# Residual ReLU of a linear layer over x, its mean, and conditioning

A Trainium2 kernel in raw Bass, and a series of changes to it. Each change is traced through the code, then its result is given.

The kernel splits `x` into eight groups of 512 rows, turns each group with vector transposes through `ps_xt`, and splits the values into high and low parts `xh` and `xl`, which the tensor engine multiplies with `w1h` and `w1l` into the four banks of `ps_y`. The per-batch bias comes from the sums in `xsum`: `mean_terms` builds `w2x` on the vector engine, `mean_bias` sums it over the partitions into `ps_mean`, and `sum_bias` adds the conditioning row and transposes the result into `bias`. The scalar engine evacuates PSUM and applies the bias and the ReLU, the vector engine turns the result back, and GpSimd adds it to `x` in `xa` before the stores. The first and last groups take row-layout paths of their own. All order between engines, and most order between dependent instructions of one engine, comes from counted semaphores such as `xl_ready`, `y_ready`, `y_free`, `w2x_step`, `mean_done` and `bias_ready`.

## The reference

~~~python
import numpy as np
import jax
import jax.numpy as jnp
def _softmax(x, axis=-1):
    return jax.nn.softmax(x, axis=axis)
def _gelu(x):
    return jax.nn.gelu(x, approximate=True)
def _silu(x):
    return jax.nn.silu(x)
def _sigmoid(x):
    return jax.nn.sigmoid(x)
def _layernorm(x, axis=-1, eps=1e-05):
    m = jnp.mean(x, axis=axis, keepdims=True)
    v = jnp.var(x, axis=axis, keepdims=True)
    return (x - m) / jnp.sqrt(v + eps)
def _scatter_add(tgt, idx, src, axis=0):
    return tgt.at[idx].add(src)
def _segment_sum(src, seg, n):
    return jax.ops.segment_sum(src, seg, n)
kernel_name = 'mk_cond_resid_d1_seqx_r2_4806c4'
def setup_inputs(seed: int=0):
    np.random.seed(seed)
    _w = jnp.asarray
    def _rec_inputs():
        import jax
        import jax.numpy as jnp
        _rk = jax.random.key(seed)
        x = 0.000341 + 1 * jax.random.normal(jax.random.fold_in(_rk, 1), (4, 1024, 512), jnp.float32)
        _lenS = 1024 - jax.random.randint(jax.random.fold_in(_rk, 7), (4,), 0, max(1, 1024 // 4) + 1, jnp.int32)
        _lenS2 = 1024 - jax.random.randint(jax.random.fold_in(_rk, 8), (4,), 0, max(1, 1024 // 4) + 1, jnp.int32)
        cond_512 = -0.003599 + 1.01223 * jax.random.normal(jax.random.fold_in(_rk, 11), (4, 256), jnp.float32)
        return (x, cond_512)
    x, cond_512 = _rec_inputs()
    def _L0_cond_setup():
        import jax, jax.numpy as jnp
        import numpy as np
        B, L, D = (8, 1024, 512)
        key = jax.random.key(seed)
        k0, k1, k2, k3 = jax.random.split(key, 4)
        hidden0 = jax.random.normal(k0, (B, D // 2), dtype=jnp.float32)
        hidden1 = jax.random.normal(k1, (B, D // 2), dtype=jnp.float32)
        x = jax.random.normal(k2, (B, L, D), dtype=jnp.float32)
        W = jax.random.normal(k3, (3 * D, D), dtype=jnp.float32) * (1.0 / np.sqrt(3 * D))
        b = jnp.zeros((D,), dtype=jnp.float32)
        return {'hidden0': hidden0, 'hidden1': hidden1, 'x': x, 'W': W, 'b': b}
    _L0_cond_all = _L0_cond_setup()
    _L0_cond_in = {k: v for k, v in _L0_cond_all.items() if k in ('W', 'b')}
    del _L0_cond_all
    return {'x': x, 'cond_512': cond_512, 'L0_cond_W': _L0_cond_in['W'], 'L0_cond_b': _L0_cond_in['b']}
def reference(x, cond_512, L0_cond_W, L0_cond_b):
    import jax
    import jax.numpy as jnp
    def _L0_cond_ref(hidden0, hidden1, x, W, b):
        import jax, jax.numpy as jnp
        import numpy as np
        B, L, D = (8, 1024, 512)
        hidden = jnp.concatenate([hidden0, hidden1], axis=-1)
        x_mean = jnp.mean(x, axis=1, keepdims=True)
        ones_L = jnp.ones((1, L, 1), dtype=x.dtype)
        fused = jnp.concatenate([x, x_mean * ones_L, hidden[:, None, :] * ones_L], axis=-1)
        relation = jax.nn.relu(jnp.einsum('bld,do->blo', fused, W) + b)
        return relation
    x = x + _L0_cond_ref(cond_512, cond_512, x, L0_cond_W, L0_cond_b)
    return x
_drawn_inputs = setup_inputs
def setup_inputs(seed=0):
    import zlib
    import numpy as np
    out = dict(_drawn_inputs(seed))
    spreads = {'L0_cond_b': (0.0, 0.1)}
    factors = {}
    for name, (base, spread) in spreads.items():
        noise = np.random.default_rng([zlib.crc32(name.encode()), seed]).standard_normal(out[name].shape)
        drawn = base * np.exp(spread * noise) if base else spread * noise
        out[name] = jnp.asarray(drawn.astype(out[name].dtype))
    for name, factor in factors.items():
        out[name] = (out[name] * factor).astype(out[name].dtype)
    return out
~~~

## The kernel

This version passes the check below.

~~~python
from contextlib import ExitStack
import concourse.bass as bass
from concourse import mybir
F32 = mybir.dt.float32
F32R = mybir.dt.float32r
BF16 = mybir.dt.bfloat16
ALU = mybir.AluOpType
ACT = mybir.ActivationFunctionType
P = 128
Q = 32
NQ = P // Q
ORDER = (0, 2, 1, 3)
LOW, HIGH = (0, 1), (2, 3)
NL = 512
HL = NL // 2
LB = NL // Q
XT_BANKS = 2
Y_BANKS = 4
SLOTS = 4
RELU_RING = 8
BACK_RING = 4
WARM = 10
def build(nc, x, cond, w, bvec, out):
    B, L, D = x.shape
    C = cond.shape[1]
    NK = D // P
    H = L // NL
    G = B * H
    CK = C // P
    LAST = G - 1
    assert D == NK * P and D == NQ * NK * Q and H == 2 and w.shape == (3 * D, D) and 2 * C == D
    assert B == 4 and NK % XT_BANKS == 0 and NK == Y_BANKS == BACK_RING and RELU_RING == H * NK
    PARTS = ((0, P), (P, P), (2 * P, 2 * P))
    FIRST = ((0, 0), (0, 1), (0, 2), (1, 0), (1, 1), (0, 3), (1, 2), (1, 3)) + tuple((2, k) for k in range(NK))
    pieces = [(0, *PARTS[part], k) for part, k in FIRST]
    pieces += [(g, 0, NL, k) for g in range(1, G) for k in range(NK)]
    def pieces_to(g):
        return 0 if isinstance(g, int) and g == 0 else NK * g + NK * (len(PARTS) - 1)
    tiles = [(g, t) for g in range(1, LAST) for t in range(NK)]
    SAVED = NK + 2
    X_FROM, X_BEHIND = 1, 4
    def has_x_step(n, shift=0):
        return 0 <= n - X_FROM - shift < NK * (G - SLOTS)
    BIAS_FROM, RELU_FROM, X0_FROM = 4, 9, 9
    xv = x.rearrange("b (h lb lm) (j e) -> (b h) j lm lb e", h=H, lm=Q, j=NQ)
    ov = out.rearrange("b (h lb lm) (j e) -> (b h) j lm lb e", h=H, lm=Q, j=NQ)
    NR = NL // P
    x_rows = x.rearrange("b (h r p) o -> (b h) p r o", h=H, p=P)
    out_rows = out.rearrange("b (h r p) o -> (b h) p r o", h=H, p=P)
    wv = w[0:2 * D, :].rearrange("(s j k m) o -> s j m k o", s=2, j=NQ, m=Q)
    w3v = w[2 * D:3 * D, :].rearrange("(r p k) o -> r p k o", r=2, k=CK)
    cv = cond.rearrange("b (j e) -> j b e", j=NQ)
    bias_line = nc.dram_tensor("bias_line", [2, D], F32).ap()
    DVE_T = NK // 2
    W1_COUNT = [16 * 2] + [16] * (NK - 1)
    def by_tile(rows):
        return rows.rearrange("p (j t m) -> p t j m", j=NQ, t=NK)
    def as_tiles(rows):
        return rows.rearrange("p t (j m) -> p t j m", j=NQ)
    with ExitStack() as ctx:
        def sb(name, shape, dt=F32):
            return ctx.enter_context(nc.sbuf_tensor(name, shape, dt))
        def psum(name, shape):
            return ctx.enter_context(nc.psum_tensor(name, shape, F32))
        def sem(name):
            return ctx.enter_context(nc.semaphore(name))
        xa = sb("xa", [P, G, LB, P])
        w1 = sb("w1", [P, NK, D])
        w2 = sb("w2", [P, NK, D])
        w3 = sb("w3", [P, 2, CK, D])
        w2x = sb("w2x", [P, D])
        ones = sb("ones", [P, Q])
        w1h = sb("w1h", [P, NK, NK, P], F32R)
        w1l = sb("w1l", [P, NK, NK, P], F32R)
        xh = sb("xh", [P, SLOTS, NK, NL], F32R)
        xl = sb("xl", [P, SLOTS, NK, NL], F32R)
        relu_t = sb("relu_t", [P, RELU_RING, NL])
        back = sb("back", [P, BACK_RING, LB, Q])
        cond_c = sb("cond_c", [P, Q, CK])
        cond_t = sb("cond_t", [P, CK, Q])
        b_row = sb("b_row", [P, P])
        xsum = sb("xsum", [P, G + len(PARTS) - 1, NK])
        bsum = sb("bsum", [P, NK])
        last_bias = sb("last_bias", [P, D])
        two_rows = sb("two_rows", [P, P])
        two_rows_r = sb("two_rows_r", [P, P], F32R)
        last_hl = sb("last_hl", [P, D // 2], F32R)
        const_row = sb("const_row", [P, P])
        bias_row = sb("bias_row", [P, 2, P])
        bias = sb("bias", [P, B, NK, Q])
        warm = sb("warm", [P, NL], BF16)
        act_warm = sb("act_warm", [P, 1])
        ps_xt = psum("ps_xt", [P, XT_BANKS, NL])
        ps_y = psum("ps_y", [P, Y_BANKS, NL])
        ps_const = psum("ps_const", [P, NL])
        ps_mean = psum("ps_mean", [P, NL])
        x0_landed = [sem(f"x0_landed{h}") for h in range(len(PARTS))]
        x_landed = [sem(f"x_landed{g}") for g in range(G)]
        w1_landed = [sem(f"w1_landed{k}") for k in range(NK)]
        w2_landed, w3_landed = sem("w2_landed"), sem("w3_landed")
        cond_landed, b_landed = sem("cond_landed"), sem("b_landed")
        stored = sem("stored")
        warm_zeroed, cond_zeroed, ones_set = sem("warm_zeroed"), sem("cond_zeroed"), sem("ones_set")
        w1h_ready, w1h_rest_ready, w1l_ready = sem("w1h_ready"), sem("w1h_rest_ready"), sem("w1l_ready")
        cond_spread, const_summed, const_ready = sem("cond_spread"), sem("const_summed"), sem("const_ready")
        parts_summed, bsum_ready = sem("parts_summed"), sem("bsum_ready")
        w2x_step = sem("w2x_step")
        mean_done, bias_summed, bias_ready = sem("mean_done"), sem("bias_summed"), sem("bias_ready")
        xt_ready, xh_ready, xl_ready = sem("xt_ready"), sem("xh_ready"), sem("xl_ready")
        y_ready, y_free, relu_done = sem("y_ready"), sem("y_free"), sem("relu_done")
        turned_back, added = sem("turned_back"), sem("added")
        last_x_landed = sem("last_x_landed")
        bias_stored, last_bias_landed = sem("bias_stored"), sem("last_bias_landed")
        first_x_landed, first_biased = sem("first_x_landed"), sem("first_biased")
        first_relu_done, first_added = sem("first_relu_done"), sem("first_added")
        last_biased, last_added = sem("last_biased"), sem("last_added")
        rows_zeroed, rows_set, rows_ready = sem("rows_zeroed"), sem("rows_set"), sem("rows_ready")
        last_hi_ready, last_hl_ready = sem("last_hi_ready"), sem("last_hl_ready")
        def load_x0(eng, part, quadrants):
            l, nl = PARTS[part]
            lbs = slice(l // Q, (l + nl) // Q)
            for j in quadrants:
                eng.dma_start(xa[Q * j:Q * j + Q, 0, lbs], xv[0, j, :, lbs]).then_inc(x0_landed[part], 16)
        def load_x(eng, g, quadrants):
            for j in quadrants:
                eng.dma_start(xa[Q * j:Q * j + Q, g], xv[g, j]).then_inc(x_landed[g], 16)
        def load_w1(eng, k, first, end):
            eng.dma_start(w1[Q * first:Q * end, k], wv[0, first:end, :, k]).then_inc(w1_landed[k], 16)
        def load_w2(eng, k):
            eng.dma_start(w2[:, k], wv[1, :, :, k]).then_inc(w2_landed, 16)
        first_y = w1
        first_x = xa[:, 0].rearrange("p lb e -> p (lb e)").rearrange("p (r o) -> p r o", r=NR)
        last_x = w3[:].rearrange("p r k o -> p (r k) o")
        def store_last(eng, r, cols, added_steps):
            eng.wait_ge(last_added, added_steps)
            eng.dma_start(out_rows[LAST, :, r, cols], last_x[:, r, cols]).then_inc(stored, 16)
        block = ctx.enter_context(nc.Block())
        @block.sync
        def _(sp):
            load_x0(sp, 0, LOW)
            load_w1(sp, 0, 0, NQ // 2)
            load_x0(sp, 1, LOW)
            for k in range(1, NK):
                load_w1(sp, k, 0, NQ)
            load_x0(sp, 2, ORDER)
            load_x(sp, 1, ORDER)
            sp.wait_ge(cond_zeroed, 1)
            for j in range(NQ):
                sp.dma_start(cond_c[Q * j:Q * j + B], cv[j].rearrange("b (m k) -> b m k", k=CK)).then_inc(cond_landed, 16)
            load_x(sp, 2, ORDER)
            for k in range(NK):
                load_w2(sp, k)
            for j in range(NQ):
                sp.dma_start(b_row[Q * j:Q * j + Q], bvec[P * j:P * j + P].partition_broadcast(Q)).then_inc(b_landed, 16)
            load_x(sp, 3, ORDER)
            for r in range(2):
                sp.dma_start(w3[:, r], w3v[r]).then_inc(w3_landed, 16)
            load_x(sp, 4, ORDER)
            load_x(sp, 5, ORDER)
            sp.wait_ge(bias_summed, 1)
            for j in range(NQ):
                sp.dma_start(bias_line[0, P * j:P * j + P], bias_row[Q * j, 0]).then_inc(bias_stored, 16)
            load_x(sp, 6, ORDER)
            sp.wait_ge(bias_stored, 16 * NQ)
            sp.dma_start(last_bias[:], bias_line[0].partition_broadcast(P)).then_inc(last_bias_landed, 16)
            load_x(sp, 7, ORDER)
            sp.wait_ge(xt_ready, pieces_to(1))
            for r in range(NR):
                sp.dma_start(first_x[:, r], x_rows[0, :, r]).then_inc(first_x_landed, 16)
            sp.wait_ge(const_summed, 1)
            for r in range(NR):
                sp.dma_start(last_x[:, r], x_rows[LAST, :, r]).then_inc(last_x_landed, 16)
            for g in range(1, LAST):
                if g == LAST - 2:
                    sp.wait_ge(bias_summed, B)
                    for j in range(NQ):
                        sp.dma_start(bias_line[1, P * j:P * j + P], bias_row[Q * j + B - 1, 1]).then_inc(bias_stored, 16)
                    sp.wait_ge(bias_stored, 16 * 2 * NQ)
                    sp.wait_ge(first_biased, NR)
                    sp.dma_start(last_bias[:], bias_line[1].partition_broadcast(P)).then_inc(last_bias_landed, 16)
                sp.wait_ge(added, NK * g)
                for j in ORDER:
                    sp.dma_start(ov[g, j], xa[Q * j:Q * j + Q, g]).then_inc(stored, 16)
                if g == LAST - 4:
                    for r in range(NR):
                        sp.wait_ge(first_added, r + 1)
                        sp.dma_start(out_rows[0, :, r], first_x[:, r]).then_inc(stored, 16)
            for r in range(NR - 1):
                store_last(sp, r, slice(0, D), r + 1)
            store_last(sp, NR - 1, slice(D // 2, D), NR + 1)
            sp.wait_ge(stored, 16 * (NR + NQ * (LAST - 1) + NR + 1))
        @block.gpsimd
        def _(pool):
            nc.gpsimd.memset(cond_c[:], 0.0).then_inc(cond_zeroed, 1)
            for k in range(NK):
                pool.wait_ge(w1h_ready, k + 1)
                pool.wait_ge(w1h_rest_ready, k + 1)
                nc.gpsimd.tensor_tensor(as_tiles(w1l[:, k]), by_tile(w1[:, k]), as_tiles(w1h[:, k]),
                                        ALU.subtract).then_inc(w1l_ready, 1)
            def residual(g, t, n):
                pool.wait_ge(turned_back, n)
                rows = xa[:, g, :, Q * t:Q * t + Q]
                nc.gpsimd.tensor_tensor(rows, rows, back[:, t], ALU.add).then_inc(added, 1)
            for n, (g, t) in enumerate(tiles):
                residual(g, t, n + 1)
                r = n - BIAS_FROM
                if 0 <= r < NR:
                    pool.wait_ge(y_free, r + 1)
                    pool.wait_ge(last_bias_landed, 16)
                    nc.gpsimd.tensor_tensor(first_y[:, r], first_y[:, r], last_bias[:], ALU.add).then_inc(first_biased, 1)
                r = n - X0_FROM
                if 0 <= r < NR:
                    pool.wait_ge(first_relu_done, r + 1)
                    pool.wait_ge(first_x_landed, 16 * NR)
                    nc.gpsimd.tensor_tensor(first_x[:, r], first_x[:, r], first_y[:, r], ALU.add).then_inc(first_added, 1)
        @block.scalar
        def _(act):
            load_x0(act, 0, HIGH)
            act.wait_ge(ones_set, 1)
            nc.scalar.activation(act_warm[:], ones[:, 0:1], ACT.Relu)
            load_w1(act, 0, NQ // 2, NQ)
            load_x0(act, 1, HIGH)
            def w1_high(k):
                act.wait_ge(w1_landed[k], W1_COUNT[k])
                nc.scalar.activation(as_tiles(w1h[:, k])[:, 0:DVE_T], by_tile(w1[:, k])[:, 0:DVE_T], ACT.Copy).then_inc(w1h_ready, 1)
            def x_high(n):
                g, l, nl, k = pieces[n]
                part = g + len(PARTS) - 1 if g else min(l // P, len(PARTS) - 1)
                act.wait_ge(xt_ready, n + 1)
                nc.scalar.activation(xh[:, g % SLOTS, k, l:l + nl], ps_xt[:, n % XT_BANKS, 0:nl], ACT.Copy,
                                     accum_out=xsum[:, part, k:k + 1]).then_inc(xh_ready, 1)
            def save_first(r):
                act.wait_ge(y_ready, r + 1)
                act.wait_ge(w1l_ready, r + 1)
                nc.scalar.activation(first_y[:, r].rearrange("p (j t m) -> p t j m", j=NQ, t=NK),
                                     ps_y[:, r].rearrange("p (t j m) -> p t j m", t=NK, j=NQ), ACT.Copy).then_inc(y_free, 1)
            def save(n):
                act.wait_ge(y_ready, NK + n + 1)
                nc.scalar.activation(relu_t[:, n], ps_y[:, tiles[n][1]], ACT.Copy).then_inc(y_free, 1)
            def relu(n):
                g, t = tiles[n]
                products, slot = ps_y[:, t], n % RELU_RING
                if n < SAVED:
                    act.wait_ge(y_free, NK + n + 1)
                    products = relu_t[:, slot]
                else:
                    act.wait_ge(y_ready, NK + n + 1)
                    if n >= RELU_RING:
                        act.wait_ge(turned_back, n + 1 - RELU_RING)
                if n == 0 or (g % H == 0 and t == 0):
                    act.wait_ge(bias_ready, g // H + 1)
                nc.scalar.activation(relu_t[:, slot], products, ACT.Relu,
                                     bias=bias[:, g // H, t, g // H:g // H + 1]).then_inc(relu_done if n < SAVED else y_free, 1)
            x_high(0)
            w1_high(0)
            for n in range(1, 5):
                x_high(n)
            w1_high(1)
            x_high(5)
            x_high(6)
            w1_high(2)
            x_high(7)
            w1_high(3)
            x_high(8)
            x_high(9)
            save_first(0)
            x_high(10)
            save_first(1)
            x_high(11)
            n_x = pieces_to(1)
            x_high(n_x)
            x_high(n_x + 1)
            save_first(2)
            save_first(3)
            x_high(n_x + 2)
            x_high(n_x + 3)
            n_x = pieces_to(H)
            x_high(n_x)
            x_high(n_x + 1)
            save(0)
            save(1)
            x_high(n_x + 2)
            x_high(n_x + 3)
            save(2)
            save(3)
            n_x = pieces_to(H + 1)
            x_high(n_x)
            x_high(n_x + 1)
            save(4)
            x_high(n_x + 2)
            x_high(n_x + 3)
            save(5)
            n_x = pieces_to(SLOTS)
            assert SAVED == 6
            for n in range(len(tiles)):
                relu(n)
                if has_x_step(n, X_BEHIND - X_FROM):
                    x_high(n_x)
                    n_x += 1
                r = n - RELU_FROM
                if 0 <= r < NR:
                    act.wait_ge(first_biased, r + 1)
                    nc.scalar.activation(first_y[:, r], first_y[:, r], ACT.Relu).then_inc(first_relu_done, 1)
            act.wait_ge(rows_set, 2)
            nc.scalar.activation(two_rows_r[:], two_rows[:], ACT.Copy).then_inc(rows_ready, 1)
            act.wait_ge(last_bias_landed, 16 * 2)
            nc.scalar.activation(last_hl[:], last_bias[:, D // 2:D], ACT.Copy).then_inc(last_hi_ready, 1)
            store_last(act, NR - 1, slice(0, D // 2), NR)
        @block.vector
        def _(dve):
            def turn_x(n):
                g, l, nl, k = pieces[n]
                if k == 0:
                    if g == 0:
                        dve.wait_ge(x0_landed[min(l // P, len(PARTS) - 1)], 16 * NQ)
                    else:
                        dve.wait_ge(x_landed[g], 16 * NQ)
                if n >= XT_BANKS:
                    dve.wait_ge(xl_ready, n + 1 - XT_BANKS)
                nc.vector.transpose(ps_xt[:, n % XT_BANKS, 0:nl],
                                    xa[:, g, l // Q:(l + nl) // Q, Q * k:Q * k + Q]).then_inc(xt_ready, 1)
            def x_low(n):
                g, l, nl, k = pieces[n]
                dve.wait_ge(xh_ready, n + 1)
                nc.vector.tensor_tensor(xl[:, g % SLOTS, k, l:l + nl], ps_xt[:, n % XT_BANKS, 0:nl],
                                        xh[:, g % SLOTS, k, l:l + nl], ALU.subtract).then_inc(xl_ready, 1)
            def turn_back(n):
                if n < SAVED:
                    dve.wait_ge(relu_done, n + 1)
                else:
                    dve.wait_ge(y_free, NK + n + 1)
                if n >= BACK_RING:
                    dve.wait_ge(added, n + 1 - BACK_RING)
                nc.vector.transpose(back[:, n % BACK_RING], relu_t[:, n % RELU_RING].rearrange("p (lb om) -> p lb om", om=Q)
                                    ).then_inc(turned_back, 1)
            def mean_terms(b):
                if b == 0:
                    for part in range(1, len(PARTS)):
                        if part > 1:
                            dve.wait_ge(parts_summed, part - 1)
                        nc.vector.tensor_tensor(xsum[:, part], xsum[:, part - 1], xsum[:, part], ALU.add).then_inc(parts_summed, 1)
                    dve.wait_ge(w2_landed, 16 * NK)
                    dve.wait_ge(parts_summed, len(PARTS) - 1)
                else:
                    dve.wait_ge(mean_done, b)
                    dve.wait_ge(w2x_step, NK * b)
                first = H * b + len(PARTS) - 1
                nc.vector.tensor_tensor(bsum[:], xsum[:, first], xsum[:, first + 1], ALU.add).then_inc(bsum_ready, 1)
                dve.wait_ge(bsum_ready, b + 1)
                nc.vector.tensor_scalar(w2x[:], w2[:, 0], bsum[:, 0:1], None, ALU.mult).then_inc(w2x_step, 1)
                for k in range(1, NK):
                    dve.wait_ge(w2x_step, NK * b + k)
                    nc.vector.scalar_tensor_tensor(out=w2x[:], in0=w2[:, k], scalar=bsum[:, k:k + 1], in1=w2x[:],
                                                   op0=ALU.mult, op1=ALU.add).then_inc(w2x_step, 1)
            def last_rows(step, r, y, cols):
                biased = relu_t[:, r, cols]
                dve.wait_ge(y_ready, NK * LAST + step)
                nc.vector.tensor_tensor(biased, y, last_bias[:, cols], ALU.add).then_inc(last_biased, 1)
                dve.wait_ge(last_biased, step)
                nc.vector.scalar_tensor_tensor(out=last_x[:, r, cols], in0=biased, scalar=0.0, in1=last_x[:, r, cols],
                                               op0=ALU.max, op1=ALU.add).then_inc(last_added, 1)
            def sum_bias(b):
                dve.wait_ge(mean_done, b + 1)
                row = bias_row[:, min(b, 1)]
                nc.vector.scalar_tensor_tensor(out=row, in0=ps_mean[:, 0:P], scalar=1.0 / L, in1=const_row[:],
                                               op0=ALU.mult, op1=ALU.add).then_inc(bias_summed, 1)
                dve.wait_ge(bias_summed, b + 1)
                nc.vector.transpose(bias[:, b], row.rearrange("p (t b) -> p t b", b=Q)).then_inc(bias_ready, 1)
            def turn_and_split(first, end):
                for n in range(first, end):
                    early = n + 1 < end and pieces[n + 1][3] > 0
                    if early:
                        turn_x(n + 1)
                    x_low(n)
                    if n + 1 < end and not early:
                        turn_x(n + 1)
            nc.vector.memset(warm[:], 0.0).then_inc(warm_zeroed, 1)
            nc.vector.memset(ones[:], 1.0).then_inc(ones_set, 1)
            nc.vector.memset(two_rows[:], 0.0).then_inc(rows_zeroed, 1)
            dve.wait_ge(rows_zeroed, 1)
            for p in (0, P // 2):
                nc.vector.memset(two_rows[p:p + 1], 1.0).then_inc(rows_set, 1)
            def w1_rest(k):
                dve.wait_ge(w1_landed[k], W1_COUNT[k])
                nc.vector.tensor_copy(as_tiles(w1h[:, k])[:, DVE_T:NK], by_tile(w1[:, k])[:, DVE_T:NK]).then_inc(w1h_rest_ready, 1)
            turn_x(0)
            turn_x(1)
            w1_rest(0)
            x_low(0)
            turn_x(2)
            x_low(1)
            turn_x(3)
            x_low(2)
            turn_x(4)
            x_low(3)
            w1_rest(1)
            turn_x(5)
            x_low(4)
            turn_x(6)
            x_low(5)
            turn_x(7)
            w1_rest(2)
            x_low(6)
            w1_rest(3)
            x_low(7)
            turn_x(8)
            turn_and_split(8, pieces_to(1))
            turn_x(pieces_to(1))
            turn_and_split(pieces_to(1), pieces_to(H))
            dve.wait_ge(cond_landed, 16 * NQ)
            nc.vector.transpose(cond_t[:], cond_c[:].rearrange("p m k -> p k m")).then_inc(cond_spread, 1)
            turn_x(pieces_to(H))
            turn_and_split(pieces_to(H), pieces_to(H + 1))
            mean_terms(0)
            n_x = pieces_to(H + 1)
            turn_x(n_x)
            turn_and_split(n_x, n_x + NK)
            dve.wait_ge(const_summed, 1)
            dve.wait_ge(b_landed, 16 * NQ)
            nc.vector.tensor_tensor(const_row[:], ps_const[:, 0:P], b_row[:], ALU.add).then_inc(const_ready, 1)
            dve.wait_ge(const_ready, 1)
            sum_bias(0)
            mean_terms(1)
            n_x = pieces_to(SLOTS)
            for n in range(len(tiles)):
                if n == 1:
                    sum_bias(1)
                elif n == X_FROM + 2 * NK:
                    sum_bias(2)
                elif n == X_FROM + 4 * NK + 1:
                    sum_bias(3)
                turn_back(n)
                if has_x_step(n):
                    k = (n - X_FROM) % NK
                    if k == 0:
                        turn_x(n_x)
                    if k < NK - 1:
                        turn_x(n_x + 1)
                    x_low(n_x)
                    n_x += 1
                    if pieces_to(SLOTS + H) == n_x:
                        mean_terms(2)
                    elif pieces_to(SLOTS + 2 * H) == n_x:
                        mean_terms(3)
            dve.wait_ge(last_bias_landed, 16 * 2)
            dve.wait_ge(last_x_landed, 16 * NR)
            for r in range(NR - 1):
                if r == NR - 2:
                    low = slice(P // 2, P)
                    dve.wait_ge(last_hi_ready, 1)
                    nc.vector.tensor_tensor(last_hl[low], last_bias[low, D // 2:D], last_hl[low], ALU.subtract).then_inc(last_hl_ready, 1)
                last_rows(r + 1, r, ps_y[:, r].rearrange("p (t j m) -> p j t m", t=NK, j=NQ), slice(0, D))
            last_rows(NR, NR - 1, ps_y[:, NR - 1, 0:D // 2], slice(0, D // 2))
            dve.wait_ge(y_ready, NK * LAST + NR + 1)
            rest = last_x[:, NR - 1, D // 2:D]
            nc.vector.scalar_tensor_tensor(out=rest, in0=ps_y[:, 0, 0:D // 2], scalar=0.0, in1=rest,
                                           op0=ALU.max, op1=ALU.add).then_inc(last_added, 1)
        @block.tensor
        def _(pe):
            pe.wait_ge(warm_zeroed, 1)
            for _n in range(WARM):
                nc.tensor.matmul(ps_mean[:], warm[:, 0:P], warm[:], start=True, stop=True)
            def mm(t, ls, lhs, rhs, start=False, stop=False):
                return nc.tensor.matmul(ps_y[:, t, ls], lhs, rhs, start=start, stop=stop, skip_group_check=True)
            def product(slot, k, t, ls=slice(0, NL)):
                mm(t, ls, w1h[:, k, t], xh[:, slot, k, ls], start=(k == 0))
                mm(t, ls, w1h[:, k, t], xl[:, slot, k, ls])
                return mm(t, ls, w1l[:, k, t], xh[:, slot, k, ls], stop=(k == NK - 1))
            def tile(g, slot, t):
                for k in range(NK):
                    if t == 0:
                        pe.wait_ge(xl_ready, pieces_to(g) + k + 1)
                    last = product(slot, k, t)
                last.then_inc(y_ready, 1)
            def mean_bias(b):
                pe.wait_ge(w2x_step, NK * b + NK)
                for j in range(NQ):
                    last = nc.tensor.matmul(ps_mean[Q * j:Q * j + Q, 0:P], ones[:, 0:Q], w2x[:, P * j:P * j + P], start=True, stop=True)
                last.then_inc(mean_done, 1)
            def first_rows(k, r, x, w, start=False, stop=False):
                return nc.tensor.matmul(ps_y[:, r], x[:, 0, k, P * r:P * r + P], w[:, k], start=start, stop=stop, skip_group_check=True)
            def first_low(k, stop=False):
                pe.wait_ge(w1l_ready, k + 1)
                for r in (0, 1):
                    last = first_rows(k, r, xh, w1l, stop=stop)
                    if stop:
                        last.then_inc(y_ready, 1)
            for k in range(NK):
                pe.wait_ge(w1h_ready, k + 1)
                pe.wait_ge(w1h_rest_ready, k + 1)
                for r in (0, 1):
                    piece = FIRST.index((r, k))
                    pe.wait_ge(xh_ready, piece + 1)
                    first_rows(k, r, xh, w1h, start=(k == 0))
                    pe.wait_ge(xl_ready, piece + 1)
                    first_rows(k, r, xl, w1h)
                if k == 0:
                    first_low(0)
                elif k > 1:
                    first_low(k - 1)
            first_low(NK - 1, stop=True)
            for k in range(NK):
                piece = FIRST.index((2, k))
                pe.wait_ge(xh_ready, piece + 1)
                if k == NK - 1:
                    pe.wait_ge(xl_ready, piece + 1)
                    for r in (2, 3):
                        first_rows(k, r, xh, w1h)
                        first_rows(k, r, xl, w1h)
                        first_rows(k, r, xh, w1l, stop=True).then_inc(y_ready, 1)
                    break
                for r in (2, 3):
                    first_rows(k, r, xh, w1h, start=(k == 0))
                pe.wait_ge(xl_ready, piece + 1)
                for r in (2, 3):
                    first_rows(k, r, xl, w1h)
                    first_rows(k, r, xh, w1l)
            pe.wait_ge(y_free, 2)
            for k in range(NK):
                pe.wait_ge(xl_ready, pieces_to(1) + k + 1)
                for t in (0, 1):
                    last = product(1, k, t)
                    if k == NK - 1:
                        last.then_inc(y_ready, 1)
            for t in (2, 3):
                pe.wait_ge(y_free, t + 1)
                tile(1, 1, t)
            def const_product():
                pe.wait_ge(cond_spread, 1)
                pe.wait_ge(w3_landed, 16 * 2)
                for r in range(2):
                    for k in range(CK):
                        for j in range(NQ):
                            last = nc.tensor.matmul(ps_const[Q * j:Q * j + Q, 0:P], cond_t[:, k], w3[:, r, k, P * j:P * j + P],
                                                    start=(r == 0 and k == 0), stop=(r == 1 and k == CK - 1))
                last.then_inc(const_summed, 1)
            for t in range(NK):
                pe.wait_ge(y_free, NK + t + 1)
                for k in range(NK):
                    if t == 0:
                        pe.wait_ge(xl_ready, pieces_to(H) + k + 1)
                    elif t == 2 and k == NK // 2:
                        const_product()
                        mean_bias(0)
                    last = product(H % SLOTS, k, t)
                last.then_inc(y_ready, 1)
            pe.wait_ge(bias_ready, 1)
            mean_bias(1)
            for g in range(H + 1, LAST):
                for t in range(NK):
                    pe.wait_ge(y_free, NK * (g - 1) + t + 1)
                    for k in range(NK):
                        if t == 0:
                            pe.wait_ge(xl_ready, pieces_to(g) + k + 1)
                        elif g == 2 * H and t == NK - 1 and k == NK // 2:
                            pe.wait_ge(bias_ready, 2)
                            mean_bias(2)
                        last = product(g % SLOTS, k, t)
                    last.then_inc(y_ready, 1)
                    if g == 3 * H and t == 2:
                        pe.wait_ge(bias_ready, 3)
                        mean_bias(3)
            def last_product(y, k, r, cols_h, cols_l, start, stop):
                rows = slice(P * r, P * r + P)
                slot = LAST % SLOTS
                nc.tensor.matmul(y, xh[:, slot, k, rows], cols_h, start=start, stop=False, skip_group_check=True)
                nc.tensor.matmul(y, xh[:, slot, k, rows], cols_l, start=False, stop=False, skip_group_check=True)
                return nc.tensor.matmul(y, xl[:, slot, k, rows], cols_h, start=False, stop=stop, skip_group_check=True)
            for r in range(NR - 1):
                pe.wait_ge(y_free, NK * (LAST - 1) + r + 1)
                for k in range(NK):
                    if r == 0:
                        pe.wait_ge(xl_ready, pieces_to(LAST) + k + 1)
                    last = last_product(ps_y[:, r], k, r, w1h[:, k], w1l[:, k], k == 0, k == NK - 1)
                last.then_inc(y_ready, 1)
            for half in range(2):
                if half == 0:
                    pe.wait_ge(y_free, NK * LAST)
                else:
                    pe.wait_ge(last_biased, 1)
                y = ps_y[:, (NR - 1) * (1 - half), 0:D // 2]
                if half == 1:
                    pe.wait_ge(rows_ready, 1)
                    pe.wait_ge(last_hl_ready, 1)
                    nc.tensor.matmul(y, two_rows_r[:], last_hl[:], start=True, stop=False, skip_group_check=True)
                for k in range(NK):
                    js = slice(half * NQ // 2, (half + 1) * NQ // 2)
                    cols_h = w1h[:, k].rearrange("p t (j m) -> p j t m", j=NQ)[:, js]
                    cols_l = w1l[:, k].rearrange("p t (j m) -> p j t m", j=NQ)[:, js]
                    last = last_product(y, k, NR - 1, cols_h, cols_l, k == 0 and half == 0, k == NK - 1)
                last.then_inc(y_ready, 1)
_INS = ['x', 'cond_512', 'L0_cond_W', 'L0_cond_b']
_OUTS = [((4, 1024, 512), 'float32')]
def kernel(**inputs):
    import numpy as _np
    import concourse.bacc as _bacc
    from concourse import mybir as _mybir
    from concourse.bass_utils import run_bass_kernel_spmd as _run
    nc = _bacc.Bacc("TRN2", target_bir_lowering=False, num_devices=1)
    arrays, args = {}, []
    for name in _INS:
        a = _np.ascontiguousarray(inputs[name])
        arrays[f"in_{name}_dram"] = a
        args.append(nc.dram_tensor(f"in_{name}_dram", a.shape, _mybir.dt.from_np(a.dtype), kind="ExternalInput").ap())
    for i, (shape, dtype) in enumerate(_OUTS):
        dt = _mybir.dt.from_np(_np.dtype(dtype))
        args.append(nc.dram_tensor(f"out_{i}_dram", shape, dt, kind="ExternalOutput").ap())
    build(nc, *args)
    r = _run(nc, [arrays], core_ids=[0])
    return r.results[0]["out_0_dram"]
~~~

## The check

Each version is built for the chip and then run in the instruction-level simulator with its race detector on. The run must end, and the outputs must be finite and agree with the reference within bounds. A version can fail by a data race (a PSUM bank conflict among them), a semaphore race, a deadlock, NaN or inf, wrong values, a read of memory that it has not written, or a refusal by the build. The simulator fills memory that was never written with NaN and refuses most reads of bytes that still belong to an earlier tile.

## Change 1, to the kernel above

~~~diff
--- before.py
+++ after.py
@@ -552,13 +552,11 @@
                     for k in range(NK):
                         if t == 0:
                             pe.wait_ge(xl_ready, pieces_to(g) + k + 1)
-                        elif g == 2 * H and t == NK - 1 and k == NK // 2:
-                            pe.wait_ge(bias_ready, 2)
+                        elif g == 2 * H and t == NK - 1 and k == 1:
                             mean_bias(2)
                         last = product(g % SLOTS, k, t)
                     last.then_inc(y_ready, 1)
                     if g == 3 * H and t == 2:
-                        pe.wait_ge(bias_ready, 3)
                         mean_bias(3)
             def last_product(y, k, r, cols_h, cols_l, start, stop):
                 rows = slice(P * r, P * r + P)
~~~

The change issues `mean_bias(2)` one step earlier in its tile, at `k == 1`, and removes the `bias_ready` waits in front of `mean_bias(2)` and `mean_bias(3)`. Two things are to be checked: whether `sum_bias(b - 1)` has finished reading `ps_mean` before `mean_bias(b)` writes it, and whether `w2x_step` reaches the awaited counts without needing tiles that the tensor engine issues after those waits.

`mean_bias(2)` waits for `w2x_step` at `NK * b + NK` = 12, a count that the last step of `mean_terms(2)` supplies. The vector engine makes that call in loop trip n = 8. `sum_bias(1)` ran at n = 1; its read of `ps_mean` increments `bias_summed`, and `dve.wait_ge(bias_summed, b + 1)` holds the engine until the read is complete. For b = 3 the count is 16, from trip 16, behind `sum_bias(2)` at n = 9. Each awaited count therefore implies a finished read.

Trip 8 needs `turn_back(8)` and `x_low(31)`. The second needs `x_high(31)`, issued after `relu(11)`, which needs `y_ready` 16 from tile (3, 3) and `turned_back` 4. The tensor engine waits inside tile (4, 3), and `mean_done` 2 came from `mean_bias(1)` long before. The scalar engine's wait for `bias_ready` 3 stands in `relu(12)`, after `x_high(31)`.

`mean_terms(3)` needs `x_high(39)` behind `relu(19)`, so `y_ready` 24 from tile (5, 3). Its consumer waits after tile (6, 2). Both counts arrive from products already issued.

Verdict: it passes the check.

Result: the version passed the check.

## Change 2, on top of change 1

~~~diff
--- before.py
+++ after.py
@@ -38,7 +38,7 @@
         return 0 if isinstance(g, int) and g == 0 else NK * g + NK * (len(PARTS) - 1)
     tiles = [(g, t) for g in range(1, LAST) for t in range(NK)]
     SAVED = NK + 2
-    X_FROM, X_BEHIND = 1, 4
+    X_FROM, X_BEHIND = 0, 3
     def has_x_step(n, shift=0):
         return 0 <= n - X_FROM - shift < NK * (G - SLOTS)
     BIAS_FROM, RELU_FROM, X0_FROM = 4, 9, 9
@@ -68,7 +68,7 @@
         w1 = sb("w1", [P, NK, D])
         w2 = sb("w2", [P, NK, D])
         w3 = sb("w3", [P, 2, CK, D])
-        w2x = sb("w2x", [P, D])
+        w2x = sb("w2x", [P, 2, D])
         ones = sb("ones", [P, Q])
         w1h = sb("w1h", [P, NK, NK, P], F32R)
         w1l = sb("w1l", [P, NK, NK, P], F32R)
@@ -342,15 +342,17 @@
                     dve.wait_ge(w2_landed, 16 * NK)
                     dve.wait_ge(parts_summed, len(PARTS) - 1)
                 else:
-                    dve.wait_ge(mean_done, b)
                     dve.wait_ge(w2x_step, NK * b)
+                    if b > 1:
+                        dve.wait_ge(mean_done, b - 1)
+                total = w2x[:, b % 2]
                 first = H * b + len(PARTS) - 1
                 nc.vector.tensor_tensor(bsum[:], xsum[:, first], xsum[:, first + 1], ALU.add).then_inc(bsum_ready, 1)
                 dve.wait_ge(bsum_ready, b + 1)
-                nc.vector.tensor_scalar(w2x[:], w2[:, 0], bsum[:, 0:1], None, ALU.mult).then_inc(w2x_step, 1)
+                nc.vector.tensor_scalar(total, w2[:, 0], bsum[:, 0:1], None, ALU.mult).then_inc(w2x_step, 1)
                 for k in range(1, NK):
                     dve.wait_ge(w2x_step, NK * b + k)
-                    nc.vector.scalar_tensor_tensor(out=w2x[:], in0=w2[:, k], scalar=bsum[:, k:k + 1], in1=w2x[:],
+                    nc.vector.scalar_tensor_tensor(out=total, in0=w2[:, k], scalar=bsum[:, k:k + 1], in1=total,
                                                    op0=ALU.mult, op1=ALU.add).then_inc(w2x_step, 1)
             def last_rows(step, r, y, cols):
                 biased = relu_t[:, r, cols]
@@ -362,7 +364,7 @@
             def sum_bias(b):
                 dve.wait_ge(mean_done, b + 1)
                 row = bias_row[:, min(b, 1)]
-                nc.vector.scalar_tensor_tensor(out=row, in0=ps_mean[:, 0:P], scalar=1.0 / L, in1=const_row[:],
+                nc.vector.scalar_tensor_tensor(out=row, in0=ps_mean[:, P * b:P * b + P], scalar=1.0 / L, in1=const_row[:],
                                                op0=ALU.mult, op1=ALU.add).then_inc(bias_summed, 1)
                 dve.wait_ge(bias_summed, b + 1)
                 nc.vector.transpose(bias[:, b], row.rearrange("p (t b) -> p t b", b=Q)).then_inc(bias_ready, 1)
@@ -415,19 +417,18 @@
             n_x = pieces_to(H + 1)
             turn_x(n_x)
             turn_and_split(n_x, n_x + NK)
+            mean_terms(1)
             dve.wait_ge(const_summed, 1)
             dve.wait_ge(b_landed, 16 * NQ)
             nc.vector.tensor_tensor(const_row[:], ps_const[:, 0:P], b_row[:], ALU.add).then_inc(const_ready, 1)
             dve.wait_ge(const_ready, 1)
             sum_bias(0)
-            mean_terms(1)
+            sum_bias(1)
             n_x = pieces_to(SLOTS)
             for n in range(len(tiles)):
-                if n == 1:
-                    sum_bias(1)
-                elif n == X_FROM + 2 * NK:
+                if n == 2 * NK + 1:
                     sum_bias(2)
-                elif n == X_FROM + 4 * NK + 1:
+                elif n == 4 * NK + 2:
                     sum_bias(3)
                 turn_back(n)
                 if has_x_step(n):
@@ -475,7 +476,7 @@
             def mean_bias(b):
                 pe.wait_ge(w2x_step, NK * b + NK)
                 for j in range(NQ):
-                    last = nc.tensor.matmul(ps_mean[Q * j:Q * j + Q, 0:P], ones[:, 0:Q], w2x[:, P * j:P * j + P], start=True, stop=True)
+                    last = nc.tensor.matmul(ps_mean[Q * j:Q * j + Q, P * b:P * b + P], ones[:, 0:Q], w2x[:, b % 2, P * j:P * j + P], start=True, stop=True)
                 last.then_inc(mean_done, 1)
             def first_rows(k, r, x, w, start=False, stop=False):
                 return nc.tensor.matmul(ps_y[:, r], x[:, 0, k, P * r:P * r + P], w[:, k], start=start, stop=stop, skip_group_check=True)
@@ -542,21 +543,21 @@
                     elif t == 2 and k == NK // 2:
                         const_product()
                         mean_bias(0)
+                    elif t == 3 and k == NK // 2:
+                        mean_bias(1)
                     last = product(H % SLOTS, k, t)
                 last.then_inc(y_ready, 1)
-            pe.wait_ge(bias_ready, 1)
-            mean_bias(1)
             for g in range(H + 1, LAST):
                 for t in range(NK):
                     pe.wait_ge(y_free, NK * (g - 1) + t + 1)
                     for k in range(NK):
                         if t == 0:
                             pe.wait_ge(xl_ready, pieces_to(g) + k + 1)
-                        elif g == 2 * H and t == NK - 1 and k == 1:
-                            mean_bias(2)
                         last = product(g % SLOTS, k, t)
                     last.then_inc(y_ready, 1)
-                    if g == 3 * H and t == 2:
+                    if g == 2 * H and t == 2:
+                        mean_bias(2)
+                    elif g == 3 * H and t == 1:
                         mean_bias(3)
             def last_product(y, k, r, cols_h, cols_l, start, stop):
                 rows = slice(P * r, P * r + P)
~~~

The change gives `w2x` two halves and `ps_mean` a column range per batch, moves the `mean_terms`, `mean_bias` and `sum_bias` calls, and starts the x steps one tile sooner. Two things are to be checked: whether each `mean_terms(b)` rewrites its `w2x` half only after `mean_bias(b - 2)` has read it, and whether `mean_bias(b)` and `sum_bias(b - 1)` are ordered on the PSUM bank of `ps_mean`.

Batches 0 and 2 share half 0 of `w2x`, batches 1 and 3 half 1. For b = 2 the vector engine waits for `mean_done` 1, carried by the last matmul of `mean_bias(0)`; for b = 3 it waits for 2. Matmuls complete in program order, so each count covers all four reads. Batch 1 is the first writer of its half. The halves hold.

`ps_mean` is `[P, NL]` in fp32, 512 × 4 = 2048 bytes: one bank, shared by all four ranges `P * b:P * b + P`. The Trainium skill's page "PSUM — Partial Sum Buffer" rules out two engines in one bank and quadrant at once, even at disjoint columns.

`mean_terms(1)` now precedes `sum_bias(0)`, so `w2x_step` reaches 8 before that read. `mean_bias(1)`, in tile (2, 3), waits for this 8, and its tile for `y_free` 8 from `save(3)`; `pe.wait_ge(bias_ready, 1)` is gone. `sum_bias(0)` waits for `mean_done` 1 from tile (2, 2). The vector read of columns 0 to 127 and the tensor write of columns 128 to 255 have no order between them.

Verdict: it fails with a data race.

Result: the version failed with a data race.

~~~text
PsumBankConflict: PSUM bank conflict (core 0): DVE READ(ps_mean) and the earlier PE WRITE(ps_mean) both use PSUM bank 7, partitions 0-31, and nothing orders them: the earlier instruction is PE instruction #169 and engine DVE is only synchronized with PE instructions through #156. Two engines may not access one 2048-byte PSUM bank within the same 32-partition quadrant at the same time, reads included and whether or not their bytes overlap (here partitions 0-31 on PE and 0-127 on DVE): the bank is one single-ported RAM per partition and the hardware does not arbitrate. On trn2 the NEFF runs to completion and NRT reports TRAINIUM_NC_ERROR_TYPE_PSUM_COLLISION (NRT_EXEC_COMPLETED_WITH_ERR, code 1004), a colliding read can return corrupted data and a colliding Activation or DVE write is mostly dropped; measured for every pairing of a PE write, an Activation read or write and a DVE read or write in one block, clean across quadrants and across banks. Order the two with a semaphore wait, or put them on different banks. (neuron-cc's scheduler fences such pairs, in a pass concourse does not run; Tile serializes the accesses to each PSUM bank.)
[cut]
~~~

## Change 3, on top of change 1

~~~diff
--- before.py
+++ after.py
@@ -38,7 +38,7 @@
         return 0 if isinstance(g, int) and g == 0 else NK * g + NK * (len(PARTS) - 1)
     tiles = [(g, t) for g in range(1, LAST) for t in range(NK)]
     SAVED = NK + 2
-    X_FROM, X_BEHIND = 1, 4
+    X_FROM, X_BEHIND = 0, 3
     def has_x_step(n, shift=0):
         return 0 <= n - X_FROM - shift < NK * (G - SLOTS)
     BIAS_FROM, RELU_FROM, X0_FROM = 4, 9, 9
@@ -68,7 +68,7 @@
         w1 = sb("w1", [P, NK, D])
         w2 = sb("w2", [P, NK, D])
         w3 = sb("w3", [P, 2, CK, D])
-        w2x = sb("w2x", [P, D])
+        w2x = sb("w2x", [P, 2, D])
         ones = sb("ones", [P, Q])
         w1h = sb("w1h", [P, NK, NK, P], F32R)
         w1l = sb("w1l", [P, NK, NK, P], F32R)
@@ -134,6 +134,8 @@
         def store_last(eng, r, cols, added_steps):
             eng.wait_ge(last_added, added_steps)
             eng.dma_start(out_rows[LAST, :, r, cols], last_x[:, r, cols]).then_inc(stored, 16)
+        def mean_bank(b):
+            return (ps_mean, ps_const)[b % 2]
         block = ctx.enter_context(nc.Block())
         @block.sync
         def _(sp):
@@ -342,15 +344,17 @@
                     dve.wait_ge(w2_landed, 16 * NK)
                     dve.wait_ge(parts_summed, len(PARTS) - 1)
                 else:
-                    dve.wait_ge(mean_done, b)
                     dve.wait_ge(w2x_step, NK * b)
+                    if b > 1:
+                        dve.wait_ge(mean_done, b - 1)
+                total = w2x[:, b % 2]
                 first = H * b + len(PARTS) - 1
                 nc.vector.tensor_tensor(bsum[:], xsum[:, first], xsum[:, first + 1], ALU.add).then_inc(bsum_ready, 1)
                 dve.wait_ge(bsum_ready, b + 1)
-                nc.vector.tensor_scalar(w2x[:], w2[:, 0], bsum[:, 0:1], None, ALU.mult).then_inc(w2x_step, 1)
+                nc.vector.tensor_scalar(total, w2[:, 0], bsum[:, 0:1], None, ALU.mult).then_inc(w2x_step, 1)
                 for k in range(1, NK):
                     dve.wait_ge(w2x_step, NK * b + k)
-                    nc.vector.scalar_tensor_tensor(out=w2x[:], in0=w2[:, k], scalar=bsum[:, k:k + 1], in1=w2x[:],
+                    nc.vector.scalar_tensor_tensor(out=total, in0=w2[:, k], scalar=bsum[:, k:k + 1], in1=total,
                                                    op0=ALU.mult, op1=ALU.add).then_inc(w2x_step, 1)
             def last_rows(step, r, y, cols):
                 biased = relu_t[:, r, cols]
@@ -362,7 +366,7 @@
             def sum_bias(b):
                 dve.wait_ge(mean_done, b + 1)
                 row = bias_row[:, min(b, 1)]
-                nc.vector.scalar_tensor_tensor(out=row, in0=ps_mean[:, 0:P], scalar=1.0 / L, in1=const_row[:],
+                nc.vector.scalar_tensor_tensor(out=row, in0=mean_bank(b)[:, 0:P], scalar=1.0 / L, in1=const_row[:],
                                                op0=ALU.mult, op1=ALU.add).then_inc(bias_summed, 1)
                 dve.wait_ge(bias_summed, b + 1)
                 nc.vector.transpose(bias[:, b], row.rearrange("p (t b) -> p t b", b=Q)).then_inc(bias_ready, 1)
@@ -415,6 +419,7 @@
             n_x = pieces_to(H + 1)
             turn_x(n_x)
             turn_and_split(n_x, n_x + NK)
+            mean_terms(1)
             dve.wait_ge(const_summed, 1)
             dve.wait_ge(b_landed, 16 * NQ)
             nc.vector.tensor_tensor(const_row[:], ps_const[:, 0:P], b_row[:], ALU.add).then_inc(const_ready, 1)
@@ -473,9 +478,13 @@
                     last = product(slot, k, t)
                 last.then_inc(y_ready, 1)
             def mean_bias(b):
+                if b == 1:
+                    pe.wait_ge(const_ready, 1)
+                elif b > 1:
+                    pe.wait_ge(bias_ready, b - 1)
                 pe.wait_ge(w2x_step, NK * b + NK)
                 for j in range(NQ):
-                    last = nc.tensor.matmul(ps_mean[Q * j:Q * j + Q, 0:P], ones[:, 0:Q], w2x[:, P * j:P * j + P], start=True, stop=True)
+                    last = nc.tensor.matmul(mean_bank(b)[Q * j:Q * j + Q, 0:P], ones[:, 0:Q], w2x[:, b % 2, P * j:P * j + P], start=True, stop=True)
                 last.then_inc(mean_done, 1)
             def first_rows(k, r, x, w, start=False, stop=False):
                 return nc.tensor.matmul(ps_y[:, r], x[:, 0, k, P * r:P * r + P], w[:, k], start=start, stop=stop, skip_group_check=True)
@@ -542,21 +551,21 @@
                     elif t == 2 and k == NK // 2:
                         const_product()
                         mean_bias(0)
+                    elif t == 3 and k == NK // 2:
+                        mean_bias(1)
                     last = product(H % SLOTS, k, t)
                 last.then_inc(y_ready, 1)
-            pe.wait_ge(bias_ready, 1)
-            mean_bias(1)
             for g in range(H + 1, LAST):
                 for t in range(NK):
                     pe.wait_ge(y_free, NK * (g - 1) + t + 1)
                     for k in range(NK):
                         if t == 0:
                             pe.wait_ge(xl_ready, pieces_to(g) + k + 1)
-                        elif g == 2 * H and t == NK - 1 and k == 1:
-                            mean_bias(2)
                         last = product(g % SLOTS, k, t)
                     last.then_inc(y_ready, 1)
-                    if g == 3 * H and t == 2:
+                    if g == 2 * H and t == 2:
+                        mean_bias(2)
+                    elif g == 3 * H and t == 1:
                         mean_bias(3)
             def last_product(y, k, r, cols_h, cols_l, start, stop):
                 rows = slice(P * r, P * r + P)
~~~

The change gives `w2x` two halves, alternates the mean products between `ps_mean` and `ps_const`, adds a `mean_terms(1)` call, moves the `mean_bias` calls and starts x steps earlier. Two things are to be checked: whether `mean_bias(b)` writes its bank only after that bank's previous reader finishes, and whether each `w2x_step` count awaited means that batch's `w2x` half is complete and stable.

`mean_bank(b)` gives batches 0 and 2 `ps_mean`, batches 1 and 3 `ps_const`. `mean_bias(1)` waits for `const_ready` 1, incremented by the addition that reads `ps_const`. `mean_bias(2)` and `mean_bias(3)` wait for `bias_ready` 1 and 2, from the transposes in `sum_bias(0)` and `sum_bias(1)`, each issued behind the `bias_summed` wait on its bank read. The banks are ordered.

The added `mean_terms(1)` stands ahead of the `const_summed` wait, and the call after `sum_bias(0)` remains, so batch 1 runs twice. `bsum_ready` is 1 after batch 0 and 2 after the first call. The repeat writes `bsum` again, yet its `dve.wait_ge(bsum_ready, b + 1)` asks for 2, which is already there. `tensor_scalar` then reads `bsum[:, 0:1]` with nothing holding it behind that write; the Trainium skill's page "VectorE: DVE Perf Modes" says program order does not make this safe.

The rewritten sums equal the old ones, so this read alone would not alter a number on a chip. The surplus steps could: `w2x_step` reaches 12, the count of `mean_bias(2)`, before `mean_terms(2)` runs. That comes after this read.

Verdict: it fails with a data race.

Result: the version failed with a data race.

~~~text
RaceCondition: Single-core race (core 0)
READ(bsum) without proper synchronization with prior op WRITE(bsum) which is DVE instruction #74, but this READ is only synchronized with DVE instructions through #72.
Prior Instruction I-620 : DVE TensorTensor wait:S[w2x_step]>=4 out=[dt.float32@bsum_set:[[4, 128], [1, 4]]] in=[dt.float32@xsum_set+16:[[40, 128], [1, 4]], dt.float32@xsum_set+20:[[40, 128], [1, 4]]] op=AluOpType.add  update:S[bsum_ready]++1
[cut]
~~~
